# A change to a kernel

A Trainium2 kernel in raw Bass for eight cores. Each change is traced through the code before it is run; then its result is given, and at the end why.

## The inputs

The reference program's inputs, by name, type and shape, before any split over the cores:

~~~text
dense_ctx: float32 [1024, 16]
ids: int32 [1024, 32]
tbl_0: float32 [12500, 64]
tbl_1: float32 [125000, 64]
tbl_2: float32 [1250, 64]
tbl_3: float32 [125000, 64]
tbl_4: float32 [125000, 64]
tbl_5: float32 [1000, 64]
tbl_6: float32 [1250, 64]
tbl_7: float32 [1000, 64]
tbl_8: float32 [1250, 64]
tbl_9: float32 [1250, 64]
tbl_10: float32 [12500, 64]
tbl_11: float32 [1000, 64]
tbl_12: float32 [1000, 64]
tbl_13: float32 [1000, 64]
tbl_14: float32 [12500, 64]
tbl_15: float32 [1250, 64]
tbl_16: float32 [12500, 64]
tbl_17: float32 [1250, 64]
tbl_18: float32 [1250, 64]
tbl_19: float32 [1250, 64]
tbl_20: float32 [1250, 64]
tbl_21: float32 [12500, 64]
tbl_22: float32 [12500, 64]
tbl_23: float32 [1000, 64]
tbl_24: float32 [1000, 64]
tbl_25: float32 [12500, 64]
tbl_26: float32 [1000, 64]
tbl_27: float32 [1000, 64]
tbl_28: float32 [1000, 64]
tbl_29: float32 [1250, 64]
tbl_30: float32 [1250, 64]
tbl_31: float32 [1000, 64]
W_top1: float32 [208, 512]
b_top1: float32 [512]
W_top2: float32 [512, 256]
b_top2: float32 [256]
W_top3: float32 [256, 1]
L0_rec_w0: float32 [128, 1024]
L0_rec_b0: float32 [128]
L0_rec_w1: float32 [128, 2048]
L0_rec_b1: float32 [128]
~~~

## The kernel

This version passes the check below.

~~~python
from contextlib import ExitStack
import numpy as np
import concourse.bass as bass
from concourse import mybir
F32 = mybir.dt.float32
F32R = mybir.dt.float32r
I32 = mybir.dt.int32
ALU = mybir.AluOpType
ACT = mybir.ActivationFunctionType
AXIS = mybir.AxisListType
CORES = 8
P = 128
FIELDS = 32
DIM = 64
HID = 64
DIRECT = 64
OUT = HID + DIRECT
N = 512
SPT = N // DIM
HALF = FIELDS // 2
GATHERS = FIELDS * SPT // P
X_ROWS = 2 * FIELDS
GROUPS = P // FIELDS
RIGHTS = FIELDS // GROUPS
UNIT = RIGHTS // 2
LEFTS = HID // FIELDS
PLAIN = (0, 0)
SPLIT = ((0, UNIT), (1, 0), (1, UNIT))
NSPLIT = len(SPLIT)
PLAINS = UNIT // 2
MIXED = UNIT - PLAINS
FIRST = 1
OTHERS = slice(0, NSPLIT, 2)
LEFT0_STEP = 4
X_SLOTS = 3
OTHER_SLOTS = 2
STACK_SLOTS = 2
PAIR_TILES = 2
SPREAD = 2
ALONE = 2 * PAIR_TILES
SETS = ((2, 3, 4), (5, 6, 7))
SET_AT = (2, 8)
PAIR_ROWS = HALF * PAIR_TILES
STACK = 3 * PAIR_ROWS
FIRST_GATHERS = 14
EARLY_GATHERS = 21
EARLY_WRITES = 6
SET_WRITES = 10
WRITE_AHEAD = 8
LATE = (0, 2, 3, 5, 7, 9, 11)
WARM = 7
KIND_ALONE = UNIT
KIND_STACK = UNIT + 1
FIRST_KINDS = UNIT + 1
KINDS = FIRST_KINDS + PAIR_TILES
def build(nc, ids, table, spreads, w0_pairs, w0_stacks, w1_blocks, W_top1, W_top2, columns, dense, out):
    S = dense.shape[1]
    DENSE = dense.shape[0]
    TILES = S // SPT
    H1, H2 = W_top1.shape[1], W_top2.shape[1]
    M1, M2 = H1 // P, H2 // P
    LOW = DIRECT + DENSE
    assert FIELDS * 2 == HID == DIM and HALF * SPT == P and TILES % PAIR_TILES == 0
    assert M1 == 2 * LEFTS and M2 == 2 and LOW <= P and EARLY_GATHERS + LATE[-1] == GATHERS * TILES
    x_dram = nc.dram_tensor("x_rows", (TILES, X_ROWS, N), F32, kind="Internal").ap()
    with ExitStack() as ctx:
        def sb(name, shape, dt=F32):
            return ctx.enter_context(nc.sbuf_tensor(name, shape, dt))
        def ps(name, shape):
            return ctx.enter_context(nc.psum_tensor(name, shape, F32))
        def sem(name):
            return ctx.enter_context(nc.semaphore(name))
        id_base = sb("id_base", [P, GATHERS * TILES + GATHERS], I32)
        table_rows = sb("table_rows", [P, GATHERS * TILES], I32)
        rows = sb("rows", [P, TILES, GATHERS, DIM])
        xrot = sb("xrot", [P, X_SLOTS, RIGHTS, N])
        xoth = sb("xoth", [P, OTHER_SLOTS, N])
        turns = sb("turns", [P, UNIT + 2, P])
        xt = sb("xt", [FIELDS, SPREAD, N])
        xlow = sb("xlow", [P, N])
        xhigh = sb("xhigh", [P, N])
        z0 = sb("z0", [P, UNIT, N])
        za = sb("za", [PAIR_TILES * FIELDS, N])
        za_early = sb("za_early", [FIELDS, SPREAD, N])
        zq = sb("zq", [P, N])
        zqh = sb("zqh", [P, N], F32R)
        zql = sb("zql", [P, N], F32R)
        zps = sb("zps", [P, STACK_SLOTS, N], F32R)
        zp = sb("zp", [P, PLAINS, N])
        zmh = sb("zmh", [P, MIXED, N], F32R)
        zml = sb("zml", [P, MIXED, N], F32R)
        z = sb("z", [P, NSPLIT, UNIT, N])
        zh = sb("zh", [P, NSPLIT, UNIT, N], F32R)
        zl = sb("zl", [P, NSPLIT, UNIT, N], F32R)
        sum_low = sb("sum_low", [P, S])
        sum_high = sb("sum_high", [P, S])
        w0 = sb("w0", [P, KINDS, OUT])
        wp = sb("wp", [P, PAIR_TILES, OUT], F32R)
        w1p = sb("w1p", [P, UNIT, OUT])
        w1mh = sb("w1mh", [P, MIXED, OUT], F32R)
        w1ml = sb("w1ml", [P, MIXED, OUT], F32R)
        w1h = sb("w1h", [P, NSPLIT, UNIT, OUT], F32R)
        w1l = sb("w1l", [P, NSPLIT, UNIT, OUT], F32R)
        cols = sb("cols", [P, columns.shape[1]])
        hA = sb("hA", [P, M1, S])
        hB = sb("hB", [P, M2, S])
        yrow = sb("yrow", [1, S])
        flat = z[:, :, :, :].rearrange("p i j n -> p i (j n)")
        w0_ab = flat[:, 1, 0:2 * FIRST_KINDS * OUT].rearrange("p (e k o) -> p e k o", e=2, k=FIRST_KINDS)
        w1s = flat[:, 2, 0:NSPLIT * UNIT * OUT].rearrange("p (i j o) -> p i j o", i=NSPLIT, j=UNIT)
        w0_st = hA[:, :, :].rearrange("p m s -> p (m s)").rearrange("p (e k o) -> p e k o", e=2, k=PAIR_TILES)
        flat_rows = rows[:, :, :, :].rearrange("p t g d -> p (t g d)")
        wA = flat_rows[:, 0:2 * H1].rearrange("p (k n) -> p k n", k=2)
        wB = flat_rows[:, 2 * H1:2 * H1 + M1 * H2].rearrange("p (m n) -> p m n", m=M1)
        x32 = zps[:, 0:SPREAD, :].bitcast(F32)
        bias0 = cols[:, 0:1]
        bias1 = cols[:, 1:2]
        biasA = cols[:, 2:2 + M1]
        biasB = cols[:, 2 + M1:2 + M1 + M2]
        wC = cols[:, 2 + M1 + M2:2 + M1 + 2 * M2]
        y0 = ps("y0", [P, N])
        other = ps("other", [P, N])
        y1 = ps("y1", [P, 2, N])
        topA = ps("topA", [P, LEFTS + MIXED, N])
        left = topA[:, 0:LEFTS, :]
        spread = [[y1[:, 0, :], y1[:, 1, :], topA[:, LEFTS, :], topA[:, LEFTS + 1, :]],
                  [y1[:, 1, :], topA[:, 1, :], y1[:, 1, :], topA[:, 1, :]]]
        turned = [y1[0:FIELDS, 0, :], y1[0:FIELDS, 1, :]]
        zm = topA[:, LEFTS:LEFTS + MIXED, :]
        def first_layer(t):
            return y1[:, 1, :] if t == 1 else y0[:]
        ids_in = sem("ids_in")
        rows_known = sem("rows_known")
        gathered = [sem(f"gathered{t}") for t in range(TILES)]
        x_written = [sem(f"x_written{t}") for t in range(TILES)]
        w0_in = sem("w0_in")
        cols_in = sem("cols_in")
        w1_in = [sem(f"w1_in{i}") for i in range(2)]
        w1p_in = sem("w1p_in")
        top_in = sem("top_in")
        w0_stack_in = sem("w0_stack_in")
        w0_folded = sem("w0_folded")
        stack_folded = sem("stack_folded")
        wp_high = sem("wp_high")
        wp_low = sem("wp_low")
        w1_high = sem("w1_high")
        w1_low = sem("w1_low")
        spreads_in = sem("spreads_in")
        x32_in = [sem(f"x32_in{t}") for t in range(SPREAD)]
        zeros_made = sem("zeros_made")
        t_spread = sem("t_spread")
        t_copied = sem("t_copied")
        x_spread = sem("x_spread")
        x_copied = sem("x_copied")
        x_first_in = [sem(f"x_first_in{s}") for s in range(X_SLOTS)]
        x_second_in = [sem(f"x_second_in{s}") for s in range(X_SLOTS)]
        other_in = [sem(f"other_in{s}") for s in range(OTHER_SLOTS)]
        other_ready = sem("other_ready")
        alone_in = [sem(f"alone_in{t}") for t in range(ALONE)]
        alone_made = sem("alone_made")
        alone_late_made = sem("alone_late_made")
        set_in = sem("set_in")
        set_made = sem("set_made")
        set_high = sem("set_high")
        set_low = sem("set_low")
        stack_in = [sem(f"stack_in{s}") for s in range(STACK_SLOTS)]
        left_ready = [sem(f"left_ready{i}") for i in range(LEFTS)]
        z0_made = sem("z0_made")
        plain_made = sem("plain_made")
        z_made = [sem(f"z_made{i}") for i in range(NSPLIT)]
        z_high = [sem(f"z_high{i}") for i in range(NSPLIT)]
        z_low = [sem(f"z_low{i}") for i in range(NSPLIT)]
        l0_done = sem("l0_done")
        plain_done = sem("plain_done")
        mixed_made = sem("mixed_made")
        mixed_high = sem("mixed_high")
        mixed_low = sem("mixed_low")
        mixed_high_done = sem("mixed_high_done")
        mixed_low_done = sem("mixed_low_done")
        w1m_high = sem("w1m_high")
        w1m_low = sem("w1m_low")
        high_done = [sem(f"high_done{i}") for i in range(NSPLIT)]
        low_done = [sem(f"low_done{i}") for i in range(NSPLIT)]
        direct_relu = sem("direct_relu")
        direct_summed = sem("direct_summed")
        last_relu = sem("last_relu")
        last_summed = sem("last_summed")
        hA_mm = sem("hA_mm")
        hA_ready = [sem(f"hA_ready{e}") for e in range(2)]
        hB_mm = sem("hB_mm")
        hB_ready = sem("hB_ready")
        y_mm = sem("y_mm")
        y_ready = sem("y_ready")
        y_out = sem("y_out")
        X_LOADS = GROUPS * 16
        OTHER_LOADS = GROUPS * 16
        STACK_LOADS = 3 * 16
        LEFT_PARTS = (2, 4)
        LOWER, UPPER = range(GROUPS // 2), range(GROUPS // 2, GROUPS)
        LAST = TILES - 1
        block = ctx.enter_context(nc.Block())
        def at_least(eng, s, value):
            if value > 0:
                eng.wait_ge(s, value)
        def view(ap, offset, dims):
            return bass.AP(ap.tensor, ap.offset + offset, [list(ap.ap[0])] + [list(d) for d in dims])
        def x_rows(t, row, dims):
            return bass.AP(x_dram.tensor, x_dram.offset + (t * X_ROWS + row) * N, [list(d) for d in dims])
        def set_pairs_before(k):
            return sum(len(s) for s in SETS[:k])
        def first_loads(t):
            return (t // X_SLOTS + (1 if t % X_SLOTS >= SPREAD else 0)) * X_LOADS
        def second_loads(t):
            return (t // X_SLOTS + 1) * X_LOADS
        def load_x(eng, t, halves, groups=range(GROUPS)):
            s = t % X_SLOTS
            for h in halves:
                for g in groups:
                    src = x_rows(t, RIGHTS * g + UNIT * h, [[N, FIELDS], [1, UNIT * N]])
                    eng.dma_start(
                        xrot[FIELDS * g:FIELDS * (g + 1), s, UNIT * h:UNIT * (h + 1), :].rearrange("p j n -> p (j n)"),
                        src).then_inc((x_second_in if h else x_first_in)[s], 16)
        def load_x32(eng, t, g):
            mine = slice(HALF * g, HALF * (g + 1))
            eng.dma_start(x32[mine, t, :].rearrange("f (s d) -> f s d", d=DIM), rows[:, t, g, :]).then_inc(x32_in[t], 16)
        def other_loads(t):
            return t // OTHER_SLOTS * OTHER_LOADS
        def load_alone(eng, t):
            g = FIELDS * (t - SPREAD)
            for part, row in ((xlow, 0), (xhigh, HALF)):
                eng.dma_start(part[g:g + FIELDS, :],
                              x_rows(t, row, [[N, FIELDS], [1, N]])).then_inc(alone_in[t], 16)
        def write_x(eng, t, copy):
            dst = x_rows(t, copy * FIELDS, [[DIM, P], [HALF * N, GATHERS], [1, DIM]])
            eng.dma_start(dst, rows[:, t, :, :]).then_inc(x_written[t], 16)
        def load_other(eng, t, groups=range(GROUPS)):
            for g in groups:
                eng.dma_start(xoth[FIELDS * g:FIELDS * (g + 1), t % OTHER_SLOTS, :],
                              x_rows(t, LEFT0_STEP * g, [[N, FIELDS], [1, N]])).then_inc(other_in[t % OTHER_SLOTS], 16)
        @block.gpsimd
        def _(pool):
            pool.wait_ge(ids_in, 16)
            nc.gpsimd.tensor_tensor(
                table_rows[:].rearrange("p (t g) -> p t g", g=GATHERS),
                id_base[:, 0:GATHERS * TILES].rearrange("p (t g) -> p t g", g=GATHERS),
                view(id_base[:], GATHERS * TILES, [[0, TILES], [1, GATHERS]]),
                ALU.add).then_inc(rows_known, 1)
            pool.wait_ge(rows_known, 1)
            def gather(n):
                t, g = divmod(n, GATHERS)
                pool.indirect_dma_start(
                    out=rows[:, t, g, :], out_offset=None, in_=table,
                    in_offset=bass.IndirectOffsetOnAxis(ap=table_rows[:, n:n + 1], axis=0),
                ).then_inc(gathered[t], 16)
            def low1(i, t):
                pool.wait_ge(z_high[i], t + 1)
                at_least(pool, low_done[i], t)
                nc.gpsimd.tensor_tensor(zl[:, i, :, :], z[:, i, :, :], zh[:, i, :, :].bitcast(F32),
                                        ALU.subtract).then_inc(z_low[i], 1)
            def products_alone_late():
                for t in range(SPREAD, ALONE):
                    pool.wait_ge(alone_in[t], 32)
                mine = slice(0, PAIR_TILES * FIELDS)
                nc.gpsimd.tensor_tensor(za[:], xlow[mine, :], xhigh[mine, :], ALU.mult).then_inc(alone_late_made, 1)
            def products_set(k):
                pool.wait_ge(set_in, 32 * set_pairs_before(k + 1))
                if k:
                    pool.wait_ge(set_high, k)
                    pool.wait_ge(set_low, k)
                mine = slice(0, PAIR_ROWS * len(SETS[k]))
                nc.gpsimd.tensor_tensor(zq[mine, :], xlow[mine, :], xhigh[mine, :], ALU.mult).then_inc(set_made, 1)
            def low_set(k):
                pool.wait_ge(set_high, k + 1)
                if k:
                    for s in range(STACK_SLOTS):
                        used = [n for n in range(SETS[0][0], SETS[k][0]) if n % STACK_SLOTS == s]
                        pool.wait_ge(stack_in[s], len(used) * STACK_LOADS)
                mine = slice(0, PAIR_ROWS * len(SETS[k]))
                nc.gpsimd.tensor_tensor(zql[mine, :], zq[mine, :], zqh[mine, :].bitcast(F32),
                                        ALU.subtract).then_inc(set_low, 1)
            def gather_late(t):
                if t < len(LATE):
                    for n in range(LATE[t - 1], LATE[t]):
                        gather(EARLY_GATHERS + n)
            for n in range(FIRST_GATHERS):
                gather(n)
            pool.wait_ge(x_copied, UNIT * SPREAD)
            for n in range(FIRST_GATHERS, EARLY_GATHERS):
                gather(n)
            low1(FIRST, 0)
            low1(0, 0)
            products_alone_late()
            low1(2, 0)
            for t in range(1, TILES):
                low1(0, t)
                if t in SET_AT:
                    products_set(SET_AT.index(t))
                gather_late(t)
                if t < LAST:
                    low1(1, t)
                if t in SET_AT:
                    low_set(SET_AT.index(t))
                if t < LAST:
                    low1(2, t)
        @block.sync
        def _(sp):
            sp.dma_start(id_base[:], ids).then_inc(ids_in, 16)
            def load_set(k):
                for m, n in enumerate(SETS[k]):
                    g = PAIR_ROWS * m
                    both = [[N, HALF], [X_ROWS * N, PAIR_TILES], [1, N]]
                    sp.dma_start(xlow[g:g + PAIR_ROWS, :], x_rows(PAIR_TILES * n, 0, both)).then_inc(set_in, 16)
                    sp.dma_start(xhigh[g:g + PAIR_ROWS, :], x_rows(PAIR_TILES * n, HALF, both)).then_inc(set_in, 16)
            def stack_pair(n):
                k = next(k for k, s in enumerate(SETS) if n in s)
                g = PAIR_ROWS * SETS[k].index(n)
                s = n % STACK_SLOTS
                sp.wait_ge(set_high, k + 1)
                sp.wait_ge(set_low, k + 1)
                if n > SETS[0][0] + 1:
                    sp.wait_ge(l0_done, PAIR_TILES * (n - 1))
                for part, source in enumerate((zqh, zqh, zql)):
                    sp.dma_start(zps[PAIR_ROWS * part:PAIR_ROWS * (part + 1), s, :].bitcast(F32),
                                 source[g:g + PAIR_ROWS, :].bitcast(F32)).then_inc(stack_in[s], 16)
            sp.wait_ge(gathered[0], 16 * GATHERS)
            sp.wait_ge(zeros_made, 2)
            load_x32(sp, 0, 0)
            for copy in range(2):
                write_x(sp, 0, copy)
            sp.wait_ge(gathered[1], 16 * GATHERS)
            for g in range(GATHERS):
                load_x32(sp, 1, g)
            for copy in range(2):
                write_x(sp, 1, copy)
            sp.wait_ge(gathered[2], 16 * GATHERS)
            for copy in range(2):
                write_x(sp, 2, copy)
            sp.wait_ge(x_written[0], 32)
            load_x(sp, 0, [1])
            sp.wait_ge(gathered[3], 16 * GATHERS)
            for copy in range(2):
                write_x(sp, 3, copy)
            sp.wait_ge(x_written[2], 32)
            load_other(sp, 2)
            load_x(sp, 2, [0])
            load_alone(sp, 2)
            sp.wait_ge(x_written[3], 32)
            load_alone(sp, 3)
            sp.wait_ge(x_written[1], 32)
            load_x(sp, 1, [1])
            load_x(sp, 2, [1])
            for t in range(4, EARLY_WRITES):
                sp.wait_ge(gathered[t], 16 * GATHERS)
                for copy in range(2):
                    write_x(sp, t, copy)
            for t in range(TILES):
                if SET_WRITES <= t + WRITE_AHEAD < TILES:
                    sp.wait_ge(gathered[t + WRITE_AHEAD], 16 * GATHERS)
                    for copy in range(2):
                        write_x(sp, t + WRITE_AHEAD, copy)
                n = t // PAIR_TILES + 1
                if t % PAIR_TILES == 0 and ALONE <= PAIR_TILES * n < TILES:
                    stack_pair(n)
                if t + X_SLOTS < TILES:
                    u = t + X_SLOTS
                    sp.wait_ge(x_written[u], 32)
                    sp.wait_ge(other_ready, u - OTHER_SLOTS + 1)
                    load_other(sp, u)
                    if t + 1 in SET_AT:
                        k = SET_AT.index(t + 1)
                        for m in SETS[k]:
                            for v in range(PAIR_TILES * m, PAIR_TILES * (m + 1)):
                                sp.wait_ge(x_written[v], 32)
                        if k:
                            sp.wait_ge(set_made, k)
                        else:
                            sp.wait_ge(alone_late_made, 1)
                        load_set(k)
                    sp.wait_ge(plain_made, t + 1)
                    sp.wait_ge(mixed_made, t + 1)
                    sp.wait_ge(z_made[1], t + 1)
                    load_x(sp, u, [0])
                    if t == 0:
                        for w in range(EARLY_WRITES, SET_WRITES):
                            sp.wait_ge(gathered[w], 16 * GATHERS)
                            for copy in range(2):
                                write_x(sp, w, copy)
                    sp.wait_ge(z_made[0], t + 1)
                    sp.wait_ge(z_made[2], t + 1)
                    load_x(sp, u, [1])
                if t == TILES - X_SLOTS:
                    for u in range(TILES):
                        sp.wait_ge(x_written[u], 32)
                    sp.dma_start(sum_low[DIRECT:LOW, :], dense).then_inc(top_in, 16)
                    sp.dma_start(wA[0:LOW, 0, :], W_top1[0:LOW, :]).then_inc(top_in, 16)
                    sp.dma_start(wA[:, 1, :], W_top1[LOW:LOW + OUT, :]).then_inc(top_in, 16)
                    sp.dma_start(wB, W_top2.rearrange("(m p) n -> p m n", p=P)).then_inc(top_in, 16)
            sp.wait_ge(y_ready, 1)
            sp.dma_start(out.rearrange("b a -> a b"), yrow[0:1, :]).then_inc(y_out, 16)
            sp.wait_ge(y_out, 16)
        @block.scalar
        def _(act):
            def place_other(t):
                act.wait_ge(other_in[t % OTHER_SLOTS], other_loads(t))
                act.wait_ge(z0_made, UNIT * t)
                nc.scalar.activation(other[:], xoth[:, t % OTHER_SLOTS, :], ACT.Copy).then_inc(other_ready, 1)
            def hidden_out(t, i):
                act.wait_ge(l0_done, t + 1)
                if i == 0:
                    at_least(act, plain_made, t)
                    at_least(act, mixed_made, t)
                    at_least(act, z_made[0], t)
                else:
                    at_least(act, z_made[1], t)
                    at_least(act, z_made[2], t)
                pieces = ((0, 0, HID), (HID, 0, HID)) if i == 0 else tuple(
                    (FIELDS * g, FIELDS * (1 - g % 2), FIELDS) for g in range(GROUPS))
                for dst, h, n in pieces:
                    nc.scalar.activation(left[dst:dst + n, i, :], first_layer(t)[DIRECT + h:DIRECT + h + n, :], ACT.Relu,
                                         bias=bias0[DIRECT + h:DIRECT + h + n, :]).then_inc(left_ready[i], 1)
            def direct_out(t):
                act.wait_ge(l0_done, t + 1)
                nc.scalar.activation(first_layer(t)[0:DIRECT, :], first_layer(t)[0:DIRECT, :], ACT.Relu,
                                     bias=bias0[0:DIRECT, :]).then_inc(direct_relu, 1)
            def last_out(t):
                act.wait_ge(low_done[NSPLIT - 1], t + 1)
                nc.scalar.activation(y1[:, t % 2, :], y1[:, t % 2, :], ACT.Relu, bias=bias1).then_inc(last_relu, 1)
            def round1(i, t):
                act.wait_ge(z_made[i], t + 1)
                at_least(act, high_done[i], t)
                at_least(act, z_low[i], t)
                nc.scalar.activation(zh[:, i, :, :], z[:, i, :, :], ACT.Copy).then_inc(z_high[i], 1)
            def round_mixed(t):
                act.wait_ge(mixed_made, t + 1)
                at_least(act, mixed_high_done, t)
                at_least(act, mixed_low, t)
                nc.scalar.activation(zmh[:], zm, ACT.Copy).then_inc(mixed_high, 1)
            def round_set(k):
                act.wait_ge(set_made, k + 1)
                if k:
                    for s in range(STACK_SLOTS):
                        used = [n for n in range(SETS[0][0], SETS[k][0]) if n % STACK_SLOTS == s]
                        act.wait_ge(stack_in[s], len(used) * STACK_LOADS)
                rows_of = slice(0, PAIR_ROWS * len(SETS[k]))
                nc.scalar.activation(zqh[rows_of, :], zq[rows_of, :], ACT.Copy).then_inc(set_high, 1)
            def copy_spread(t, j):
                act.wait_ge(x_spread, UNIT * t + j + 1)
                nc.scalar.activation(xrot[:, t, j, :], spread[t][j], ACT.Copy).then_inc(x_copied, 1)
            def copy_turned(t):
                act.wait_ge(t_spread, t + 1)
                nc.scalar.activation(xt[:, t, :], turned[t], ACT.Copy).then_inc(t_copied, 1)
            act.dma_start(cols[:], columns).then_inc(cols_in, 16)
            act.wait_ge(zeros_made, 1)
            act.dma_start(turns[0:FIELDS, :, :], spreads).then_inc(spreads_in, 16)
            act.wait_ge(ids_in, 16)
            nc.scalar.activation(hB[:, 0, 0:1], id_base[:, 0:1].bitcast(F32), ACT.Copy)
            act.dma_start(w0_ab, w0_pairs).then_inc(w0_in, 16)
            act.wait_ge(gathered[0], 16 * GATHERS)
            act.wait_ge(zeros_made, 2)
            load_x32(act, 0, 1)
            act.dma_start(w1p[:], w1_blocks[:, 0, :, :]).then_inc(w1p_in, 16)
            act.dma_start(w1s[:, FIRST, :, :], w1_blocks[:, 1 + FIRST, :, :]).then_inc(w1_in[0], 16)
            act.dma_start(w0_st, w0_stacks).then_inc(w0_stack_in, 16)
            act.dma_start(w1s[:, OTHERS, :, :], w1_blocks[:, 1 + OTHERS.start:1 + OTHERS.stop:OTHERS.step, :, :]).then_inc(w1_in[1], 16)
            for j in range(UNIT):
                copy_spread(0, j)
            copy_turned(0)
            act.wait_ge(w1p_in, 16)
            nc.scalar.activation(w1mh[:], w1p[:, PLAINS:UNIT, :], ACT.Copy).then_inc(w1m_high, 1)
            act.wait_ge(w1_in[0], 16)
            nc.scalar.activation(w1h[:, FIRST, :, :], w1s[:, FIRST, :, :], ACT.Copy).then_inc(w1_high, 1)
            act.wait_ge(stack_folded, 1)
            nc.scalar.activation(wp[0:STACK, :, :], w0[0:STACK, KIND_STACK:KINDS, :], ACT.Copy).then_inc(wp_high, 1)
            act.wait_ge(w1_in[1], 16)
            nc.scalar.activation(w1h[:, OTHERS, :, :], w1s[:, OTHERS, :, :], ACT.Copy).then_inc(w1_high, 1)
            act.wait_ge(cols_in, 16)
            hidden_out(0, 0)
            copy_spread(1, 0)
            copy_spread(1, 1)
            direct_out(0)
            copy_spread(1, 2)
            copy_spread(1, 3)
            copy_turned(1)
            act.wait_ge(x_copied, UNIT * SPREAD)
            hidden_out(0, 1)
            round_mixed(0)
            round1(FIRST, 0)
            round1(0, 0)
            place_other(2)
            round1(2, 0)
            hidden_out(1, 0)
            direct_out(1)
            hidden_out(1, 1)
            for t in range(1, TILES):
                round1(0, t)
                round1(1, t)
                round_mixed(t)
                if t + 2 < TILES:
                    place_other(t + 2)
                round1(2, t)
                if t in SET_AT:
                    round_set(SET_AT.index(t))
                if t + 1 < TILES:
                    direct_out(t + 1)
                    hidden_out(t + 1, 0)
                    hidden_out(t + 1, 1)
                last_out(t - 1)
            last_out(LAST)
            for m in range(0, M1, 2):
                act.wait_ge(hA_mm, m + 1)
                nc.scalar.activation(hA[:, m, :], topA[:, m, 0:S], ACT.Relu,
                                     bias=biasA[:, m:m + 1]).then_inc(hA_ready[0], 1)
            for m in range(M2):
                act.wait_ge(hB_mm, m + 1)
                nc.scalar.activation(hB[:, m, :], (y0 if m else other)[:, 0:S], ACT.Relu,
                                     bias=biasB[:, m:m + 1]).then_inc(hB_ready, 1)
            act.wait_ge(y_mm, 1)
            nc.scalar.activation(yrow[0:1, :], y1[0:1, 0, 0:S], ACT.Copy).then_inc(y_ready, 1)
        @block.vector
        def _(dve):
            def low_weights(units, n):
                dve.wait_ge(w1_high, n)
                nc.vector.tensor_tensor(w1l[:, units, :, :], w1s[:, units, :, :], w1h[:, units, :, :].bitcast(F32),
                                        ALU.subtract).then_inc(w1_low, 1)
            def low_stack():
                dve.wait_ge(wp_high, 1)
                mine = slice(PAIR_ROWS, 2 * PAIR_ROWS)
                nc.vector.tensor_tensor(wp[mine, :, :], w0[mine, KIND_STACK:KINDS, :], wp[mine, :, :].bitcast(F32),
                                        ALU.subtract).then_inc(wp_low, 1)
            def products_alone(t):
                dve.wait_ge(t_copied, t + 1)
                nc.vector.tensor_tensor(za_early[:, t, :], other[0:FIELDS, :], xt[:, t, :], ALU.mult).then_inc(alone_made, 1)
            def products0_start(t):
                dve.wait_ge(other_ready, t + 1)
                at_least(dve, l0_done, t)
                for j in range(UNIT):
                    dve.wait_ge(x_copied, UNIT * t + j + 1)
                    nc.vector.tensor_tensor(z0[:, j, :], other[:], xrot[:, t, j, :], ALU.mult).then_inc(z0_made, 1)
            def products0(t):
                s = t % X_SLOTS
                dve.wait_ge(x_first_in[s], first_loads(t))
                dve.wait_ge(other_ready, t + 1)
                dve.wait_ge(l0_done, t)
                nc.vector.tensor_tensor(z0[:], view(other[:], 0, [[0, UNIT], [1, N]]), xrot[:, s, 0:UNIT, :],
                                        ALU.mult).then_inc(z0_made, UNIT)
            def operands(unit, t):
                i, first = unit
                s = t % X_SLOTS
                dve.wait_ge(left_ready[i], (t + 1) * LEFT_PARTS[i])
                if first:
                    dve.wait_ge(x_second_in[s], second_loads(t))
                elif t < SPREAD:
                    dve.wait_ge(x_copied, UNIT * (t + 1))
                else:
                    dve.wait_ge(x_first_in[s], first_loads(t))
                return view(left[:, i, :], 0, [[0, UNIT], [1, N]]), xrot[:, s, first:first + UNIT, :]
            def products_plain(t):
                hidden, x = operands(PLAIN, t)
                at_least(dve, plain_done, t)
                nc.vector.tensor_tensor(zp[:], hidden[:, 0:PLAINS, :], x[:, 0:PLAINS, :], ALU.mult).then_inc(plain_made, 1)
            def products_mixed(t):
                hidden, x = operands(PLAIN, t)
                at_least(dve, mixed_low, t)
                nc.vector.tensor_tensor(zm, hidden[:, PLAINS:UNIT, :], x[:, PLAINS:UNIT, :],
                                        ALU.mult).then_inc(mixed_made, 1)
            def low_mixed(t):
                dve.wait_ge(mixed_high, t + 1)
                at_least(dve, mixed_low_done, t)
                nc.vector.tensor_tensor(zml[:], zm, zmh[:].bitcast(F32), ALU.subtract).then_inc(mixed_low, 1)
            def products1(i, t):
                hidden, x = operands(SPLIT[i], t)
                at_least(dve, z_low[i], t)
                nc.vector.tensor_tensor(z[:, i, :, :], hidden, x, ALU.mult).then_inc(z_made[i], 1)
            def low1(i, t):
                dve.wait_ge(z_high[i], t + 1)
                at_least(dve, low_done[i], t)
                nc.vector.tensor_tensor(zl[:, i, :, :], z[:, i, :, :], zh[:, i, :, :].bitcast(F32),
                                        ALU.subtract).then_inc(z_low[i], 1)
            def sum_direct(t):
                dve.wait_ge(direct_relu, t + 1)
                nc.vector.reduce_sum(sum_low[0:DIRECT, t * SPT:(t + 1) * SPT],
                                     first_layer(t)[0:DIRECT, :].rearrange("p (a d) -> p a d", d=DIM),
                                     axis=AXIS.X).then_inc(direct_summed, 1)
            def sum_last(t):
                dve.wait_ge(last_relu, t + 1)
                nc.vector.reduce_sum(sum_high[:, t * SPT:(t + 1) * SPT],
                                     y1[:, t % 2, :].rearrange("p (a d) -> p a d", d=DIM),
                                     axis=AXIS.X).then_inc(last_summed, 1)
            nc.vector.memset(turns[:], 0.0).then_inc(zeros_made, 1)
            nc.vector.memset(x32, 0.0).then_inc(zeros_made, 1)
            nc.vector.memset(zq[:], 0.0).then_inc(zeros_made, 1)
            dve.wait_ge(w0_in, 16)
            nc.vector.tensor_tensor(w0[:, 0:FIRST_KINDS, :], w0_ab[:, 0, :, :], w0_ab[:, 1, :, :], ALU.add).then_inc(w0_folded, 1)
            dve.wait_ge(w0_folded, 1)
            nc.vector.tensor_copy(w0[0:FIELDS, 0, :], w0_ab[0:FIELDS, 0, 0, :]).then_inc(w0_folded, 1)
            products0_start(0)
            products_alone(0)
            dve.wait_ge(w1m_high, 1)
            nc.vector.tensor_tensor(w1ml[:], w1p[:, PLAINS:UNIT, :], w1mh[:].bitcast(F32), ALU.subtract).then_inc(w1m_low, 1)
            low_weights(FIRST, 1)
            dve.wait_ge(w0_stack_in, 16)
            nc.vector.tensor_tensor(w0[:, KIND_STACK:KINDS, :], w0_st[:, 0, :, :], w0_st[:, 1, :, :],
                                    ALU.add).then_inc(stack_folded, 1)
            low_stack()
            low_weights(OTHERS, 2)
            products_plain(0)
            products_mixed(0)
            products0_start(1)
            products_alone(1)
            sum_direct(0)
            products1(FIRST, 0)
            products1(0, 0)
            low_mixed(0)
            dve.wait_ge(w1_low, 2)
            products1(2, 0)
            for t in range(1, TILES):
                if t + 1 < TILES:
                    products0(t + 1)
                sum_direct(t)
                products1(0, t)
                products_plain(t)
                if t > 1:
                    sum_last(t - 2)
                products1(1, t)
                products_mixed(t)
                products1(2, t)
                low_mixed(t)
            sum_last(LAST - 1)
            low1(1, LAST)
            low1(2, LAST)
            sum_last(LAST)
            for m in range(1, M1, 2):
                dve.wait_ge(hA_mm, m + 1)
                nc.vector.tensor_scalar(hA[:, m, :], topA[:, m, 0:S], biasA[:, m:m + 1], 0.0, op0=ALU.add,
                                        op1=ALU.max).then_inc(hA_ready[1], 1)
        @block.tensor
        def _(pe):
            def layer0(t):
                y = first_layer(t)
                if t == 1:
                    pe.wait_ge(t_copied, SPREAD)
                elif t:
                    last_used = 1 if t == 2 else t
                    for i in range(LEFTS):
                        pe.wait_ge(left_ready[i], last_used * LEFT_PARTS[i])
                    pe.wait_ge(direct_summed, last_used)
                for j in range(UNIT):
                    pe.wait_ge(z0_made, UNIT * t + j + 1)
                    nc.tensor.matmul(y, w0[:, j, :], z0[:, j, :], start=(j == 0), stop=False)
                if t < SPREAD:
                    pe.wait_ge(alone_made, t + 1)
                    mm = nc.tensor.matmul(y, w0[0:HALF, KIND_ALONE, :], za_early[0:HALF, t, :], start=False, stop=True)
                elif t < ALONE:
                    pe.wait_ge(alone_late_made, 1)
                    mine = slice(FIELDS * (t - SPREAD), FIELDS * (t - SPREAD) + HALF)
                    mm = nc.tensor.matmul(y, w0[mine, KIND_ALONE, :], za[mine, :], start=False, stop=True)
                else:
                    n = t // PAIR_TILES
                    s = n % STACK_SLOTS
                    pe.wait_ge(stack_in[s], len([m for m in range(SETS[0][0], n + 1) if m % STACK_SLOTS == s]) * STACK_LOADS)
                    mm = nc.tensor.matmul(y, wp[0:STACK, t % PAIR_TILES, :], zps[0:STACK, s, :], start=False, stop=True)
                mm.then_inc(l0_done, 1)
            def layer1_plain(t):
                at_least(pe, last_summed, t - 1)
                if t == 1:
                    for i in range(LEFTS):
                        pe.wait_ge(left_ready[i], (t + 1) * LEFT_PARTS[i])
                    pe.wait_ge(direct_summed, t + 1)
                pe.wait_ge(plain_made, t + 1)
                for j in range(PLAINS):
                    mm = nc.tensor.matmul(y1[:, t % 2, :], w1p[:, j, :], zp[:, j, :], start=(j == 0), stop=False)
                mm.then_inc(plain_done, 1)
            def mixed_highs(t):
                pe.wait_ge(mixed_high, t + 1)
                for j in range(MIXED):
                    for w in (w1mh, w1ml):
                        mm = nc.tensor.matmul(y1[:, t % 2, :], w[:, j, :], zmh[:, j, :], start=False, stop=False)
                mm.then_inc(mixed_high_done, 1)
            def mixed_lows(t):
                pe.wait_ge(mixed_low, t + 1)
                for j in range(MIXED):
                    mm = nc.tensor.matmul(y1[:, t % 2, :], w1mh[:, j, :], zml[:, j, :], start=False, stop=False)
                mm.then_inc(mixed_low_done, 1)
            def layer1_high(i, t):
                pe.wait_ge(z_high[i], t + 1)
                for j in range(UNIT):
                    for w in (w1h, w1l):
                        mm = nc.tensor.matmul(y1[:, t % 2, :], w[:, i, j, :], zh[:, i, j, :], start=False, stop=False)
                mm.then_inc(high_done[i], 1)
            def layer1_low(i, t):
                pe.wait_ge(z_low[i], t + 1)
                for j in range(UNIT):
                    mm = nc.tensor.matmul(y1[:, t % 2, :], w1h[:, i, j, :], zl[:, i, j, :], start=False,
                                          stop=(i == NSPLIT - 1 and j == UNIT - 1))
                mm.then_inc(low_done[i], 1)
            def spread_x(t):
                pe.wait_ge(x32_in[t], GATHERS * 16)
                if t:
                    pe.wait_ge(z0_made, UNIT * t)
                    pe.wait_ge(alone_made, t)
                nc.tensor.matmul(other[:], turns[:, 0, :], x32[:, t, :], start=True, stop=True).then_inc(other_ready, 1)
                for j in range(UNIT):
                    if t:
                        pe.wait_ge(x_copied, (2, 4, 5, 6)[j])
                    nc.tensor.matmul(spread[t][j], turns[:, 1 + j, :], x32[:, t, :], start=True, stop=True).then_inc(x_spread, 1)
                pe.wait_ge(x_copied, (1, 7)[t])
                nc.tensor.matmul(turned[t], turns[:, 1 + UNIT, 0:FIELDS], x32[:, t, :], start=True, stop=True).then_inc(t_spread, 1)
            pe.wait_ge(zeros_made, 3)
            pe.wait_ge(ids_in, 16)
            for _ in range(WARM):
                nc.tensor.matmul(y1[:, 1, :], zq[:, 0:OUT], zq[:], start=True, stop=True)
            pe.wait_ge(spreads_in, 16)
            spread_x(0)
            pe.wait_ge(w0_folded, 2)
            layer0(0)
            spread_x(1)
            pe.wait_ge(w1p_in, 16)
            layer1_plain(0)
            layer0(1)
            pe.wait_ge(w1m_low, 1)
            mixed_highs(0)
            pe.wait_ge(w1_low, 1)
            layer1_high(FIRST, 0)
            pe.wait_ge(w1_low, 2)
            layer1_high(0, 0)
            mixed_lows(0)
            layer1_low(FIRST, 0)
            layer1_high(2, 0)
            for t in range(1, TILES):
                if t + 1 == ALONE:
                    pe.wait_ge(wp_low, 1)
                if t + 1 < TILES:
                    layer0(t + 1)
                if t == 1:
                    layer1_low(0, 0)
                layer1_plain(t)
                layer1_low(2, t - 1)
                layer1_high(0, t)
                layer1_high(1, t)
                layer1_low(0, t)
                mixed_highs(t)
                layer1_high(2, t)
                mixed_lows(t)
                if t == LAST:
                    pe.wait_ge(top_in, 4 * 16)
                    pe.wait_ge(direct_summed, TILES)
                    pe.wait_ge(plain_made, TILES)
                    pe.wait_ge(mixed_low, TILES)
                    for i in range(NSPLIT):
                        pe.wait_ge(z_made[i], TILES)
                    for m in range(M1):
                        nc.tensor.matmul(topA[:, m, 0:S], wA[0:LOW, 0, m * P:(m + 1) * P], sum_low[0:LOW, :],
                                         start=True, stop=False)
                layer1_low(1, t)
            layer1_low(2, LAST)
            pe.wait_ge(last_summed, TILES)
            for m in range(M1):
                nc.tensor.matmul(topA[:, m, 0:S], wA[:, 1, m * P:(m + 1) * P], sum_high[:], start=False,
                                 stop=True).then_inc(hA_mm, 1)
            for a in range(M1):
                pe.wait_ge(hA_ready[a % 2], a // 2 + 1)
                for m in range(M2):
                    mm = nc.tensor.matmul((y0 if m else other)[:, 0:S], wB[:, a, m * P:(m + 1) * P], hA[:, a, :],
                                          start=(a == 0), stop=(a == M1 - 1))
                    if a == M1 - 1:
                        mm.then_inc(hB_mm, 1)
            for m in range(M2):
                pe.wait_ge(hB_ready, m + 1)
                mm = nc.tensor.matmul(y1[0:1, 0, 0:S], wC[:, m:m + 1], hB[:, m, :],
                                      start=(m == 0), stop=(m == M2 - 1))
            mm.then_inc(y_mm, 1)
def pair_fields():
    g, q = (a.reshape(P, 1) for a in np.unravel_index(np.arange(P), (GROUPS, FIELDS)))
    j = np.arange(UNIT).reshape(1, UNIT)
    left = np.broadcast_to((LEFT0_STEP * g + q) % FIELDS, (P, UNIT))
    right = (RIGHTS * g + j + q) % FIELDS
    r, tile = (a.reshape(P, 1) for a in np.unravel_index(np.arange(P) % PAIR_ROWS, (HALF, PAIR_TILES)))
    mine = (tile == np.arange(PAIR_TILES).reshape(1, PAIR_TILES)) & (np.arange(P).reshape(P, 1) < STACK)
    alone = q < HALF
    left = np.concatenate([left, np.where(alone, q, FIELDS), np.where(mine, r, FIELDS)], axis=1)
    right = np.concatenate([right, np.where(alone, q + HALF, FIELDS), np.where(mine, r + HALF, FIELDS)], axis=1)
    return left, right
def kernel(**inputs):
    import concourse.bacc as bacc
    from concourse.bass_utils import run_bass_kernel_spmd
    a = {name: np.asarray(value) for name, value in inputs.items()}
    ids, dense = a["ids"], a["dense_ctx"]
    B = ids.shape[0]
    S = B // CORES
    TILES = S // SPT
    tables = [a[f"tbl_{f}"] for f in range(FIELDS)]
    table = np.concatenate(tables, axis=0)
    starts = np.cumsum([0] + [t.shape[0] for t in tables[:-1]]).astype(np.int32)
    base = np.repeat(starts.reshape(GATHERS, HALF), SPT, axis=1).T
    def direct_first(w):
        return np.concatenate([w[HID:], w[:HID]], axis=0)
    w0 = direct_first(a["L0_rec_w0"]).reshape(OUT, FIELDS, FIELDS)
    w0 = np.pad(w0, ((0, 0), (0, 1), (0, 1))).transpose(1, 2, 0)
    left, right = pair_fields()
    both = np.stack([w0[left, right], w0[right, left]], axis=1)
    w0_pairs = np.ascontiguousarray(both[:, :, :FIRST_KINDS])
    w0_stacks = np.ascontiguousarray(both[:, :, FIRST_KINDS:])
    w1 = a["L0_rec_w1"].reshape(OUT, HID, FIELDS).transpose(1, 2, 0)
    g, q = (v.reshape(P, 1) for v in np.unravel_index(np.arange(P), (GROUPS, FIELDS)))
    j = np.arange(UNIT).reshape(1, UNIT)
    units = [w1[FIELDS * ((g + i) % LEFTS) + q, (RIGHTS * g + first + j + q) % FIELDS] for i, first in (PLAIN,) + SPLIT]
    w1_blocks = np.ascontiguousarray(np.stack(units, axis=1))
    m = np.arange(P)
    turned = [(LEFT0_STEP * (m // FIELDS) + m) % FIELDS] + [(RIGHTS * (m // FIELDS) + k + m) % FIELDS for k in range(UNIT)] + [(HALF + m) % FIELDS]
    spreads = np.stack([np.arange(FIELDS).reshape(FIELDS, 1) == f for f in turned], axis=1).astype(np.float32)
    W1 = a["W_top1"]
    W_top1 = np.concatenate([W1[:DIRECT], W1[DIRECT + OUT:], W1[DIRECT:DIRECT + OUT]], axis=0)
    W_top2 = np.ascontiguousarray(a["W_top2"])
    columns = np.concatenate([direct_first(a["L0_rec_b0"]).reshape(P, 1), a["L0_rec_b1"].reshape(P, 1),
                              a["b_top1"].reshape(-1, P).T, a["b_top2"].reshape(-1, P).T,
                              a["W_top3"].reshape(-1, P).T], axis=1)
    columns = np.ascontiguousarray(columns)
    maps = []
    for core in range(CORES):
        mine = slice(core * S, (core + 1) * S)
        by_row = ids[mine].reshape(TILES, SPT, GATHERS, HALF).transpose(3, 1, 0, 2).reshape(P, TILES * GATHERS)
        maps.append({"in_ids": np.ascontiguousarray(np.concatenate([by_row, base], axis=1)),
                     "in_table": table, "in_spreads": spreads, "in_w0": w0_pairs, "in_w0_stacks": w0_stacks, "in_w1": w1_blocks, "in_W_top1": W_top1,
                     "in_W_top2": W_top2, "in_columns": columns,
                     "in_dense": np.ascontiguousarray(dense[mine].T)})
    nc = bacc.Bacc("TRN2", target_bir_lowering=False)
    aps = {name: nc.dram_tensor(name, v.shape, mybir.dt.from_np(v.dtype), kind="ExternalInput").ap()
           for name, v in maps[0].items()}
    out = nc.dram_tensor("out_y", (S, 1), F32, kind="ExternalOutput").ap()
    build(nc, aps["in_ids"], aps["in_table"], aps["in_spreads"], aps["in_w0"], aps["in_w0_stacks"], aps["in_w1"], aps["in_W_top1"], aps["in_W_top2"],
          aps["in_columns"], aps["in_dense"], out)
    r = run_bass_kernel_spmd(nc, maps, core_ids=list(range(CORES)))
    return np.concatenate([r.results[core]["out_y"] for core in range(CORES)], axis=0)
~~~

## The check

Each version is built for the chip and then run in the instruction-level simulator with its race detector on. The run must end, and the outputs must be finite and agree with the reference within bounds. A version can fail by a data race, a semaphore race, a deadlock, NaN or inf, wrong values, a read of memory that it has not written, or a refusal by the build. The simulator fills memory that was never written with NaN and refuses most reads of bytes that still belong to an earlier tile.

## Change 1, to the kernel above

~~~diff
--- before.py
+++ after.py
@@ -43,11 +43,11 @@
 PAIR_ROWS = HALF * PAIR_TILES
 STACK = 3 * PAIR_ROWS
 FIRST_GATHERS = 14
-EARLY_GATHERS = 21
+EARLY_GATHERS = 28
 EARLY_WRITES = 6
 SET_WRITES = 10
 WRITE_AHEAD = 8
-LATE = (0, 2, 3, 5, 7, 9, 11)
+LATE = (0, 1, 2, 3, 4)
 WARM = 7
 KIND_ALONE = UNIT
 KIND_STACK = UNIT + 1
@@ -109,6 +109,7 @@
         w0_ab = flat[:, 1, 0:2 * FIRST_KINDS * OUT].rearrange("p (e k o) -> p e k o", e=2, k=FIRST_KINDS)
         w1s = flat[:, 2, 0:NSPLIT * UNIT * OUT].rearrange("p (i j o) -> p i j o", i=NSPLIT, j=UNIT)
         w0_st = hA[:, :, :].rearrange("p m s -> p (m s)").rearrange("p (e k o) -> p e k o", e=2, k=PAIR_TILES)
+        z_first = [z[:, 0, :, :], z[:, 1, :, :], z[:, 1, :, :]]
         flat_rows = rows[:, :, :, :].rearrange("p t g d -> p (t g d)")
         wA = flat_rows[:, 0:2 * H1].rearrange("p (k n) -> p k n", k=2)
         wB = flat_rows[:, 2 * H1:2 * H1 + M1 * H2].rearrange("p (m n) -> p m n", m=M1)
@@ -239,12 +240,6 @@
                               x_rows(t, LEFT0_STEP * g, [[N, FIELDS], [1, N]])).then_inc(other_in[t % OTHER_SLOTS], 16)
         @block.gpsimd
         def _(pool):
-            pool.wait_ge(ids_in, 16)
-            nc.gpsimd.tensor_tensor(
-                table_rows[:].rearrange("p (t g) -> p t g", g=GATHERS),
-                id_base[:, 0:GATHERS * TILES].rearrange("p (t g) -> p t g", g=GATHERS),
-                view(id_base[:], GATHERS * TILES, [[0, TILES], [1, GATHERS]]),
-                ALU.add).then_inc(rows_known, 1)
             pool.wait_ge(rows_known, 1)
             def gather(n):
                 t, g = divmod(n, GATHERS)
@@ -253,8 +248,8 @@
                     in_offset=bass.IndirectOffsetOnAxis(ap=table_rows[:, n:n + 1], axis=0),
                 ).then_inc(gathered[t], 16)
             def low1(i, t):
-                pool.wait_ge(z_high[i], t + 1)
-                at_least(pool, low_done[i], t)
+                pool.wait_ge(z_high[i], t)
+                at_least(pool, low_done[i], t - 1)
                 nc.gpsimd.tensor_tensor(zl[:, i, :, :], z[:, i, :, :], zh[:, i, :, :].bitcast(F32),
                                         ALU.subtract).then_inc(z_low[i], 1)
             def products_alone_late():
@@ -287,10 +282,7 @@
             pool.wait_ge(x_copied, UNIT * SPREAD)
             for n in range(FIRST_GATHERS, EARLY_GATHERS):
                 gather(n)
-            low1(FIRST, 0)
-            low1(0, 0)
             products_alone_late()
-            low1(2, 0)
             for t in range(1, TILES):
                 low1(0, t)
                 if t in SET_AT:
@@ -359,7 +351,8 @@
                     for copy in range(2):
                         write_x(sp, t + WRITE_AHEAD, copy)
                 n = t // PAIR_TILES + 1
-                if t % PAIR_TILES == 0 and ALONE <= PAIR_TILES * n < TILES:
+                stacked = t % PAIR_TILES == 0 and ALONE <= PAIR_TILES * n < TILES
+                if stacked and t + X_SLOTS >= TILES:
                     stack_pair(n)
                 if t + X_SLOTS < TILES:
                     u = t + X_SLOTS
@@ -380,6 +373,8 @@
                     sp.wait_ge(mixed_made, t + 1)
                     sp.wait_ge(z_made[1], t + 1)
                     load_x(sp, u, [0])
+                    if stacked:
+                        stack_pair(n)
                     if t == 0:
                         for w in range(EARLY_WRITES, SET_WRITES):
                             sp.wait_ge(gathered[w], 16 * GATHERS)
@@ -423,12 +418,15 @@
                 nc.scalar.activation(first_layer(t)[0:DIRECT, :], first_layer(t)[0:DIRECT, :], ACT.Relu,
                                      bias=bias0[0:DIRECT, :]).then_inc(direct_relu, 1)
             def last_out(t):
-                act.wait_ge(low_done[NSPLIT - 1], t + 1)
+                if t:
+                    act.wait_ge(low_done[NSPLIT - 1], t)
+                else:
+                    act.wait_ge(high_done[NSPLIT - 1], 1)
                 nc.scalar.activation(y1[:, t % 2, :], y1[:, t % 2, :], ACT.Relu, bias=bias1).then_inc(last_relu, 1)
             def round1(i, t):
                 act.wait_ge(z_made[i], t + 1)
-                at_least(act, high_done[i], t)
-                at_least(act, z_low[i], t)
+                act.wait_ge(high_done[i], t)
+                at_least(act, z_low[i], t - 1)
                 nc.scalar.activation(zh[:, i, :, :], z[:, i, :, :], ACT.Copy).then_inc(z_high[i], 1)
             def round_mixed(t):
                 act.wait_ge(mixed_made, t + 1)
@@ -484,10 +482,8 @@
             act.wait_ge(x_copied, UNIT * SPREAD)
             hidden_out(0, 1)
             round_mixed(0)
-            round1(FIRST, 0)
-            round1(0, 0)
+            act.wait_ge(alone_made, SPREAD)
             place_other(2)
-            round1(2, 0)
             hidden_out(1, 0)
             direct_out(1)
             hidden_out(1, 1)
@@ -569,11 +565,16 @@
                 nc.vector.tensor_tensor(zml[:], zm, zmh[:].bitcast(F32), ALU.subtract).then_inc(mixed_low, 1)
             def products1(i, t):
                 hidden, x = operands(SPLIT[i], t)
-                at_least(dve, z_low[i], t)
-                nc.vector.tensor_tensor(z[:, i, :, :], hidden, x, ALU.mult).then_inc(z_made[i], 1)
+                if t == 0 and i == 2:
+                    dve.wait_ge(high_done[FIRST], 1)
+                if t == 1:
+                    for m in ((0,), (2,), range(NSPLIT))[i]:
+                        dve.wait_ge(high_done[m], 1)
+                at_least(dve, z_low[i], t - 1)
+                nc.vector.tensor_tensor(z[:, i, :, :] if t else z_first[i], hidden, x, ALU.mult).then_inc(z_made[i], 1)
             def low1(i, t):
-                dve.wait_ge(z_high[i], t + 1)
-                at_least(dve, low_done[i], t)
+                dve.wait_ge(z_high[i], t)
+                at_least(dve, low_done[i], t - 1)
                 nc.vector.tensor_tensor(zl[:, i, :, :], z[:, i, :, :], zh[:, i, :, :].bitcast(F32),
                                         ALU.subtract).then_inc(z_low[i], 1)
             def sum_direct(t):
@@ -588,6 +589,12 @@
                                      axis=AXIS.X).then_inc(last_summed, 1)
             nc.vector.memset(turns[:], 0.0).then_inc(zeros_made, 1)
             nc.vector.memset(x32, 0.0).then_inc(zeros_made, 1)
+            dve.wait_ge(ids_in, 16)
+            nc.vector.tensor_tensor(
+                table_rows[:].rearrange("p (t g) -> p t g", g=GATHERS),
+                id_base[:, 0:GATHERS * TILES].rearrange("p (t g) -> p t g", g=GATHERS),
+                view(id_base[:], GATHERS * TILES, [[0, TILES], [1, GATHERS]]),
+                ALU.add).then_inc(rows_known, 1)
             nc.vector.memset(zq[:], 0.0).then_inc(zeros_made, 1)
             dve.wait_ge(w0_in, 16)
             nc.vector.tensor_tensor(w0[:, 0:FIRST_KINDS, :], w0_ab[:, 0, :, :], w0_ab[:, 1, :, :], ALU.add).then_inc(w0_folded, 1)
@@ -681,14 +688,20 @@
                 for j in range(MIXED):
                     mm = nc.tensor.matmul(y1[:, t % 2, :], w1mh[:, j, :], zml[:, j, :], start=False, stop=False)
                 mm.then_inc(mixed_low_done, 1)
+            def layer1_first(i):
+                pe.wait_ge(z_made[i], 1)
+                for j in range(UNIT):
+                    mm = nc.tensor.matmul(y1[:, 0, :], w1s[:, i, j, :], z_first[i][:, j, :], start=False,
+                                          stop=(i == NSPLIT - 1 and j == UNIT - 1))
+                mm.then_inc(high_done[i], 1)
             def layer1_high(i, t):
-                pe.wait_ge(z_high[i], t + 1)
+                pe.wait_ge(z_high[i], t)
                 for j in range(UNIT):
                     for w in (w1h, w1l):
                         mm = nc.tensor.matmul(y1[:, t % 2, :], w[:, i, j, :], zh[:, i, j, :], start=False, stop=False)
                 mm.then_inc(high_done[i], 1)
             def layer1_low(i, t):
-                pe.wait_ge(z_low[i], t + 1)
+                pe.wait_ge(z_low[i], t)
                 for j in range(UNIT):
                     mm = nc.tensor.matmul(y1[:, t % 2, :], w1h[:, i, j, :], zl[:, i, j, :], start=False,
                                           stop=(i == NSPLIT - 1 and j == UNIT - 1))
@@ -719,22 +732,19 @@
             layer0(1)
             pe.wait_ge(w1m_low, 1)
             mixed_highs(0)
-            pe.wait_ge(w1_low, 1)
-            layer1_high(FIRST, 0)
+            layer1_first(FIRST)
+            layer1_first(0)
+            mixed_lows(0)
+            layer1_first(2)
             pe.wait_ge(w1_low, 2)
-            layer1_high(0, 0)
-            mixed_lows(0)
-            layer1_low(FIRST, 0)
-            layer1_high(2, 0)
             for t in range(1, TILES):
                 if t + 1 == ALONE:
                     pe.wait_ge(wp_low, 1)
                 if t + 1 < TILES:
                     layer0(t + 1)
-                if t == 1:
-                    layer1_low(0, 0)
                 layer1_plain(t)
-                layer1_low(2, t - 1)
+                if t > 1:
+                    layer1_low(2, t - 1)
                 layer1_high(0, t)
                 layer1_high(1, t)
                 layer1_low(0, t)
~~~

### Trace

1. Hunks in order.
 - `EARLY_GATHERS` 21→28 and `LATE` shortened: gather indices on Pool.
 - `z_first` added: views of `z` slots 0, 1, 1.
 - The index add moves from Pool to the vector engine: `table_rows`, `rows_known`.
 - Pool, vector and PE low/high waits shift by one: `z_high`, `z_low`, `low_done`. Pool's three tile-0 `low1` calls go.
 - SP: `stack_pair(n)` moves behind `load_x(sp, u, [0])`: `zps`, `stack_in`.
 - ACT: `last_out`, `round1` waits change. Tile-0 rounds go, and a wait on `alone_made` stands before `place_other(2)`.
 - Vector: `products1` gets `high_done` waits and writes `z_first` at t=0.
 - PE: `layer1_first` replaces tile-0 high and low passes, reading `w1s` directly into `y1[:, 0]`.

2. Gathers. GATHERS is 32·8/128 = 2. The assert needs 28+4 = 2·TILES, and the old one needed 21+11 = 32, so TILES is 16 and the build assert holds. Pool issues 0..13, then 14..27, then `gather_late(t)` for t=1..4 issues 28, 29, 30, 31. Each index appears once. SP waits for tile 14 (gathers 28, 29) at its t=6 and tile 15 at t=7. Pool issues those at its t=1..4, before anything that depends on tiles 14 and 15.

3. Index add on the vector engine. It waits `ids_in` ≥ 16, writes `table_rows`, increments `rows_known`; Pool waits `rows_known` ≥ 1 before any gather. So the writer is ordered with the gathers' reads. Is it exact? The Trainium skill's VectorE page states that integer operands are computed in FP32, exact only below 2^24. The printed table shapes sum to 487,250 rows, below 2^24; 2^24 rows of 64 floats would be 4 GiB of table. `zeros_made` still rises 1, 2, 3 on one engine. The extra wait is on SP's first DMA, which waits for nothing.

4. Who owns each `z` slot at tile 0? `w0_ab` lies in slot 1 (2·5·128 = 1280 of 2048 elements), `w1s` in slot 2 (3·4·128 = 1536). `products1(FIRST, 0)` writes slot 1 after the vector engine's own reads of `w0_ab`. `products1(0, 0)` writes slot 0. `products1(2, 0)` writes slot 1 again, and slot 1 is still read by `layer1_first(1)`; `dve.wait_ge(high_done[FIRST], 1)` stands in front. Slot 2 stays untouched, so `w1s` survives.

5. At t=1: `products1(0, 1)` waits `high_done[0]` ≥ 1, covering the PE read of slot 0. `products1(1, 1)` waits `high_done[2]` ≥ 1, covering the PE read of slot 1's second contents. `products1(2, 1)` overwrites `w1s` and waits for all three. ACT's reads of `w1s` precede `w1_high` = 2, which the vector engine awaited in `low_weights(OTHERS, 2)`; its own reads raise `w1_low`, and `dve.wait_ge(w1_low, 2)` before `products1(2, 0)` covers them. No overwritten weights.

6. Are `w1s` bytes landed before PE reads them? `layer1_first` waits only `z_made[i]` ≥ 1. That increment is behind `low_weights(OTHERS, 2)`, which waits `w1_high` ≥ 2, and ACT made that after `w1_in[0]` and `w1_in[1]` reached 16. The chain is transitive and complete. Both matmul operands are fp32 in SBUF, the same kind as `w1p` with `zp`.

7. Counter shift. `z_high[i]` is now t after tile t, and `low1` waits t. `z_low[i]` is t after tile t; `layer1_low` waits t. `low1` needs `zl` free of tile t−1: `low_done` ≥ t−1. `round1(i, t)` needs `zh` free: `high_done` counts `layer1_first` as 1, so tile t−1 gives t, as waited; `z_low` ≥ t−1 covers the low reader. `products1` for t=2 waits `z_low` ≥ 1, which follows the ACT rounding and the low read of tile 1. For t=15: `low1(1, LAST)` waits 15 and 14; both are reached. The tail's `z_made[i]` ≥ 16 still counts tile 0. All agree.

8. `y1[:, 0]` accumulation: `layer1_plain(0)` starts it, then mixed highs, firsts 1 and 0, mixed lows, first 2. No other start into that bank occurs between, since `layer0(1)` uses `y1[:, 1]`. Each tile-0 product is added once: full fp32 replaces high plus low. `last_out(0)` waits `high_done[2]` ≥ 1, the last matmul there, and the skill's TensorE page has matmuls completing in program order. For t ≥ 1, `low_done[2]` ≥ t names tile t. `layer1_plain(2)` waits `last_summed` ≥ 1.

9. Did the removed ACT rounds carry an order? `place_other(2)` writes bank `other`, which `products0_start(1)` and `products_alone(1)` read. `z0_made` ≥ 8 covers the first; the new `act.wait_ge(alone_made, SPREAD)` covers the second. It also orders ACT's `other_ready` increment after PE's two, because the vector engine waited for `other_ready` 2. `hidden_out(1, 0)` has its own waits for `plain_made`, `mixed_made`, `z_made[0]`; `hidden_out(1, 1)` for `z_made[1]` and `z_made[2]`. The left banks stay protected.

10. Deadlock at the start? The vector engine at `products1(2, 0)` needs PE's `layer1_first(1)`, behind `mixed_highs(0)`, behind ACT's `round_mixed(0)`. ACT reaches that after `hidden_out(0, 1)`, which needs only `l0_done` 1 and `x_copied` 8. PE's `mixed_lows(0)` needs `low_mixed(0)`, which comes before `products1(2, 0)` on the vector queue. ACT's `alone_made` 2 comes before the vector engine's first `products1`. PE's `w1_low` 2 is already made. Layer0(2) needs `alone_late_made`; Pool reaches it after gathers alone, and SP's `load_alone` does not wait for layer 1. No cycle.

11. `stack_pair` move. n=2..7 at t=2, 4, .., 12; t+3 is at most 15, so the inner site always serves them and the outer never fires. At t=2 SP waits `z_made[1]` ≥ 3, then `set_high` and `set_low` ≥ 1. ACT makes `set_high` after `round1(2, 2)`; Pool makes `set_low` after `low1(1, 2)`; neither needs layer0(4), which PE runs at t=3. The set loads were issued at SP's t=1. At t=8, n=5 repeats this with counts 2 and `l0_done` ≥ 8. At t=12, n=7 needs `l0_done` 12 and `z_made[1]` 13; layer0(14) runs at PE's t=13. `round_set(1)` waits for pairs 2, 3, 4, issued at t=2, 4, 6. The delayed second half of tile t+3 is needed three tiles later. `stack_in` counts keep their order.

12. Weighing. No fault was met. The riskiest new access is `products1(2, 0)` writing slot 1 over operands PE reads, closed by `dve.wait_ge(high_done[FIRST], 1)`, with the overwrite of `w1s` at t=1 closed by the `range(NSPLIT)` waits. The forecast is a pass.

Verdict before the run: it passes the check (chance of passing: 88 in 100).

### Result

The version passed the check. It also gave the right result on a Trainium2 chip.

## Why change 1 passed

A near version failed with a data race:

~~~text
PsumBankConflict: PSUM bank conflict (core 0): Activation WRITE(other) and the earlier DVE READ(other) both use PSUM bank 1, partitions 0-31, and nothing orders them: the earlier instruction is DVE instruction #23 and engine Activation is only synchronized with DVE instructions through #22.
Prior Instruction I-1362 : DVE TensorTensor wait:S[t_copied]>=2 out=[dt.float32@za_early_set+512:[[1024, 32], [1, 512]]] in=[dt.float32@other_set:[[512, 32], [1, 512]], dt.float32@xt_set+512:[[1024, 32], [1, 512]]] op=AluOpType.mult  update:S[alone_made]++1
[cut]
~~~

From that version to this one:

~~~diff
--- before.py
+++ after.py
@@ -483,4 +483,5 @@
             hidden_out(0, 1)
             round_mixed(0)
+            act.wait_ge(alone_made, SPREAD)
             place_other(2)
             hidden_out(1, 0)
~~~

The weak place is bank `other`. `products_alone(1)` reads `other[0:FIELDS, :]` after `products0_start(1)`, and `place_other(2)` rewrites the bank from ACT. Its wait `act.wait_ge(z0_made, UNIT * t)` asks for 4·2 = 8, which the last product of `products0_start(1)` meets. That is one vector instruction too early.

In the kernel before the change, `round1(FIRST, 0)` and `round1(0, 0)` stood ahead of `place_other(2)`. They waited for `z_made`, raised later than `products_alone(1)` on the vector queue, so they covered the read by accident. The change removes both. `round_mixed(0)` does not help, since `mixed_made` 1 comes before `products0_start(1)`.

`act.wait_ge(alone_made, SPREAD)` restores the order. The near version differs only by lacking it. Its message names I-1362, waiting `t_copied` ≥ 2, reading `other` and raising `alone_made`: that is `products_alone(1)`. "Only synchronized with DVE instructions through #22" fits the eighth `z0_made`. The message gives no tile number, but the ACT write is `place_other(2)`: only `place_other` writes `other` from ACT, and its later calls wait for `z0_made` 12 or more, which is raised after I-1362 on the vector queue.

The rule comes from the message and from the skill's PSUM page: two engines on one bank × quadrant must be ordered. Here the write would also replace data still to be read.

The trace in hindsight. Step 9 decided it: it saw that `z0_made` ≥ 8 covers only `products0_start(1)` and closed the rest with the `alone_made` wait, exactly what the near version lacks.

Step 10, "Pool reaches it after gathers alone", is false: Pool first passes `pool.wait_ge(x_copied, UNIT * SPREAD)`, that is 8, and `products_alone_late` itself waits `alone_in` ≥ 32 for tiles 2 and 3. No cycle follows: ACT makes those copies before `round_mixed(0)`, the PE matmuls that they copy stand before `layer1_plain(0)`, and SP issues both `load_alone` calls before its tile loop.

Step 3 rested on the row count, 487,250 by the printed table shapes. The right result on the chip settles the index add for the tested inputs; larger tables are not run.

To carry over. When instructions are removed from an engine's queue, list every wait that went with them, and check that each later PSUM write on that engine still waits for the last reader of the bank, not merely for an earlier instruction on the reader's queue.
